# A change to a kernel

A Trainium2 kernel in Tile for eight cores. Each change is traced through the code before it is run; then its result is given, and at the end why.

## The inputs

From the reference program:

~~~python
kernel_name = 'mk_decoder_postln_d1_seqx_r8_f3acb7'
~~~

The reference program's inputs, by name, type and shape, before any split over the cores:

~~~text
x: bfloat16 [4, 256, 256]
ctx_1024: bfloat16 [4, 256, 128]
L0_attn_Wq: bfloat16 [256, 256]
L0_attn_Wk: bfloat16 [256, 256]
L0_attn_Wv: bfloat16 [256, 256]
L0_attn_Wo: bfloat16 [256, 256]
L0_attn_lambda_q1: bfloat16 [8]
L0_attn_lambda_k1: bfloat16 [8]
L0_attn_lambda_q2: bfloat16 [8]
L0_attn_lambda_k2: bfloat16 [8]
L0_attn_subln_weight: bfloat16 [16]
L0_xattn_Wq: bfloat16 [128, 128]
L0_xattn_bq: bfloat16 [128]
L0_xattn_Wk: bfloat16 [128, 128]
L0_xattn_bk: bfloat16 [128]
L0_ffn_w_gate: bfloat16 [1024, 256]
L0_ffn_w_up: bfloat16 [1024, 256]
L0_ffn_w_down: bfloat16 [256, 1024]
~~~

## The kernel

This version passes the check below.

~~~python
import math
import concourse.bass as bass
import concourse.tile as tile
from concourse import mybir
from concourse.libnrt import get_dma_mask_from_physical, logical_to_physical_core_id, PhysicalAddress
F32 = mybir.dt.float32
BF = mybir.dt.bfloat16
I32 = mybir.dt.int32
ALU = mybir.AluOpType
ACTF = mybir.ActivationFunctionType
AX = mybir.AxisListType
ENG = mybir.EngineType
LAMBDA_INIT = 0.8 - 0.6 * math.exp(-0.3 * 12)
EPS = 1e-5
NEG = -30000.0
BIG = 3.4028234e38
GROUP = [list(range(8))]
ARRIVE = [(0, 1, 1), (2, 1, 1), (1, 1, 1), (3, 1, 1)]
def input_shard_spec():
    return {
        "x": (("core_a", "core_b"), None, None),
        "ctx_1024": (("core_a", "core_b"), None, None),
        "L0_ffn_w_gate": (("core_a", "core_b", "hbm"), None),
        "L0_ffn_w_up": (("core_a", "core_b", "hbm"), None),
        "L0_ffn_w_down": (None, ("core_a", "core_b", "hbm")),
    }
def kernel(tc, ins, outs):
    nc = tc.nc
    out = outs[0]
    with (
        tc.tile_pool(name="const", bufs=1) as cp,
        tc.tile_pool(name="work", bufs=1) as wp,
        tc.tile_pool(name="small", bufs=2) as sp,
        tc.tile_pool(name="ps_sc", bufs=2, space=bass.MemoryType.PSUM) as ps_sc,
        tc.tile_pool(name="ps_av", bufs=1, space=bass.MemoryType.PSUM) as ps_av,
        tc.tile_pool(name="ps_ms", bufs=2, space=bass.MemoryType.PSUM) as ps_ms,
        tc.manual_schedule(engines={ENG.PE, ENG.DVE, ENG.Activation, ENG.Pool, ENG.SP}),
    ):
        body(tc, nc, ins, out, cp, wp, sp, ps_sc, ps_av, ps_ms)
def body(tc, nc, ins, out, cp, wp, sp, ps_sc, ps_av, ps_ms):
    V, S, G, PE, SY = nc.vector, nc.scalar, nc.gpsimd, nc.tensor, nc.sync
    def rows(a):
        return a.rearrange("(c p) d -> p c d", p=128)
    def ms(shape, dt=F32):
        return ps_ms.tile(shape, dt, tag="ms", name="ms")
    def sc(shape=(128, 2, 512), dt=F32):
        return ps_sc.tile(list(shape), dt, tag="sc", name="sc")
    PW = ps_av.tile([128, 512], F32, tag="pw", name="pw")
    P0 = ps_av.tile([128, 512], F32, tag="p0", name="p0")
    xin = cp.tile([128, 2, 256], BF, name="xin")
    wk = cp.tile([128, 2, 256], BF, name="wk")
    wq = cp.tile([128, 2, 256], BF, name="wq")
    wv = cp.tile([128, 2, 256], BF, name="wv")
    wo = cp.tile([128, 2, 256], BF, name="wo")
    ctx = cp.tile([128, 2, 128], BF, name="ctx")
    xw = cp.tile([128, 2, 128], BF, name="xw")
    bqk = cp.tile([128, 2], BF, name="bqk")
    b32 = cp.tile([128, 2], F32, name="b32")
    ffl = cp.tile([128, 3, 256], BF, name="ffl")
    lamv = cp.tile([128, 4, 8], BF, name="lamv")
    gcol = cp.tile([128, 1], BF, name="gcol")
    SY.dma_start(out=xin[:], in_=rows(ins["x"][0]))
    S.dma_start(out=wq[:], in_=rows(ins["L0_attn_Wq"][:, :]))
    S.preload_act_table_set("natural_log_exp_and_others")
    for j, n in enumerate(["lambda_q1", "lambda_k1", "lambda_q2", "lambda_k2"]):
        S.dma_start(out=lamv[:, j, :], in_=bass.AP(tensor=ins[f"L0_attn_{n}"], offset=0, ap=[[0, 128], [1, 8]]))
    SY.dma_start(out=wk[:], in_=rows(ins["L0_attn_Wk"][:, :]))
    SY.dma_start(out=wv[:], in_=rows(ins["L0_attn_Wv"][:, :]))
    SY.dma_start(out=ctx[:], in_=rows(ins["ctx_1024"][0]))
    SY.dma_start(out=xw[:, 0, :], in_=ins["L0_xattn_Wq"][:, :])
    SY.dma_start(out=xw[:, 1, :], in_=ins["L0_xattn_Wk"][:, :])
    SY.dma_start(out=bqk[:, 0:1], in_=ins["L0_xattn_bq"][:].unsqueeze(1))
    SY.dma_start(out=bqk[:, 1:2], in_=ins["L0_xattn_bk"][:].unsqueeze(1))
    SY.dma_start(out=ffl[:, 0, :], in_=ins["L0_ffn_w_gate"][:, :])
    SY.dma_start(out=ffl[:, 1, :], in_=ins["L0_ffn_w_up"][:, :])
    SY.dma_start(out=ffl[:, 2, :].rearrange("p (c h) -> p c h", c=2), in_=rows(ins["L0_ffn_w_down"][:, :]))
    SY.dma_start(out=wo[:], in_=rows(ins["L0_attn_Wo"][:, :]))
    SY.dma_start(out=gcol[:], in_=bass.AP(tensor=ins["L0_attn_subln_weight"], offset=0, ap=[[0, 8], [1, 16], [1, 1]]))
    wz = cp.tile([128, 384], BF, name="wz")
    I2 = cp.tile([128, 130], BF, name="I2")
    TR = cp.tile([128, 130], BF, name="TR")
    S_own = cp.tile([128, 64], BF, name="S_own")
    nmk = cp.tile([128, 64], BF, name="nmk")
    msk = cp.tile([128, 64], BF, name="msk")
    dm = cp.tile([128, 4], F32, name="dm")
    CM = cp.tile([128, 2, 256], BF, name="CM")
    ON = cp.tile([128, 128], BF, name="ON")
    one_c = cp.tile([128, 1], BF, name="one_c")
    V.memset(one_c[:], 1.0)
    ip = cp.tile([128, 4], I32, name="ip")
    ik = cp.tile([128, 4], I32, name="ik")
    E0 = [wp.tile([128, 16, 128], BF, name=f"E0_{c}") for c in range(2)]
    E1 = wp.tile([128, 32, 128], BF, name="E1")
    va = wp.tile([128, 2, 16, 17], BF, name="va")
    eps_h = cp.tile([128, 1], F32, name="eps_h")
    eps_2 = cp.tile([128, 1], F32, name="eps_2")
    eps_3 = cp.tile([128, 1], F32, name="eps_3")
    V.memset(wz[:], 0.0)
    V.memset(CM[:], -1.0 / 256.0)
    V.memset(eps_h[:], 16.0 * EPS)
    V.memset(eps_2[:], EPS * EPS)
    V.memset(eps_3[:], EPS)
    pid = G.partition_id()
    par = pid % 2
    G.iota(ip[:], pattern=[[0, 4]], base=0, channel_multiplier=1)
    G.iota(ik[:], pattern=[[1, 4]], base=0, channel_multiplier=0)
    G.memset(I2[:], 1.0)
    G.affine_select(out=I2[:], in_=I2[:], pattern=[[1, 130]], compare_op=ALU.is_equal, fill=0.0, base=0, channel_multiplier=-1)
    G.tensor_copy(out=S_own[:], in_=I2[:, bass.ds(par, 64, step=2)])
    G.memset(TR[:], 0.0)
    G.affine_select(out=TR[:], in_=TR[:], pattern=[[1, 130]], compare_op=ALU.is_ge, fill=NEG, base=0, channel_multiplier=-1)
    G.tensor_copy(out=nmk[:], in_=TR[:, bass.ds(par, 64, step=2)])
    G.tensor_scalar(out=msk[:], in0=nmk[:], scalar1=0.0, scalar2=None, op0=ALU.is_equal)
    G.memset(va[:, :, :, 16:17], 1.0)
    V.memset(E1[:, 0:16, 0:64], 0.0)
    V.memset(E1[:, 16:32, 0:64], 0.0)
    V.memset(ON[:], 1.0 / 256.0)
    for c in range(2):
        V.tensor_tensor(out=CM[:, c, c * 128:(c + 1) * 128], in0=CM[:, c, c * 128:(c + 1) * 128], in1=I2[:, 0:128], op=ALU.add)
    ident = I2[:, 0:128]
    V.tensor_scalar(out=ip[:], in0=ip[:], scalar1=3, scalar2=3, op0=ALU.arith_shift_right, op1=ALU.bitwise_and)
    V.tensor_tensor(out=dm[:], in0=ip[:], in1=ik[:], op=ALU.is_equal)
    V.tensor_scalar(out=dm[:], in0=dm[:], scalar1=8 ** -0.5, scalar2=None, op0=ALU.mult)
    def warm(n, bank, first=False):
        for _ in range(n):
            PE.matmul(bank[:, 288:512], lhsT=wz[:, 0:128], rhs=wz[:, 128:352], start=first, stop=True, skip_group_check=True)
    xT = wp.tile([128, 2, 256], BF, name="xT")
    xoT = wp.tile([128, 2, 128], BF, name="xoT")
    wT = {n: wp.tile([128, 2, 256], BF, name=f"w{n}T") for n in "qkvo"}
    kT = wp.tile([128, 2, 256], BF, name="kT")
    qx = wp.tile([128, 2, 4, 128], BF, name="qx")
    warm(10, PW, True)
    p = sc((128, 2, 256), BF)
    for c in range(2):
        for d in range(2):
            PE.transpose(p[:, d, c * 128:(c + 1) * 128], xin[:, c, d * 128:(d + 1) * 128], ident)
    V.tensor_copy(out=xT[:], in_=p[:])
    p = ms([128, 2, 128])
    for d in range(2):
        for c in range(2):
            PE.matmul(p[:, d, c * 64:(c + 1) * 64], lhsT=xin[:, c, d * 128:(d + 1) * 128], rhs=S_own[:], start=True, stop=True)
    S.copy(out=xoT[:], in_=p[:])
    def wtr(n, src, e, ps, copy):
        for d in range(2):
            PE.transpose(ps[:, d, :], src[:, e, d * 128:(d + 1) * 128], ident)
        copy(out=wT[n][:, :, e * 128:(e + 1) * 128], in_=ps[:])
    def qproj(e, p):
        for d in range(2):
            PE.matmul(p, lhsT=wT["q"][:, d, e * 128:(e + 1) * 128], rhs=xoT[:, d, :], start=d == 0, stop=d == 1)
        V.tensor_tensor(
            out=qx[:, e, :, :],
            in0=p.unsqueeze(1).broadcast_to([128, 4, 128]),
            in1=dm[:].unsqueeze(2).broadcast_to([128, 4, 128]),
            op=ALU.mult,
        )
    def kproj(e, p, copy):
        for d in range(2):
            PE.matmul(p, lhsT=wT["k"][:, d, e * 128:(e + 1) * 128], rhs=xT[:, d, :], start=d == 0, stop=d == 1)
        copy(out=kT[:, e, :], in_=p)
    wtr("q", wq, 0, ms([128, 2, 128], BF), V.tensor_copy)
    wtr("k", wk, 0, sc((128, 2, 128), BF), S.copy)
    wtr("q", wq, 1, ms([128, 2, 128], BF), V.tensor_copy)
    qproj(0, P0[:, 0:128])
    kproj(0, PW[:, 0:256], S.copy)
    lp = cp.tile([128, 2, 8], F32, name="lp")
    ls = cp.tile([128, 2], F32, name="ls")
    V.tensor_tensor(out=lp[:], in0=lamv[:, 0::2, :], in1=lamv[:, 1::2, :], op=ALU.mult)
    wtr("k", wk, 1, ms([128, 2, 128], BF), V.tensor_copy)
    pav = [t[:, 0:272].rearrange("p (u j) -> p u j", j=17) for t in (P0, PW)]
    def bias(p, n):
        for b in range(2):
            PE.matmul(
                p[:, b, 0:n].rearrange("p (k t) -> p k t", k=4)[:, :, 0:64],
                lhsT=ident, rhs=nmk[:].unsqueeze(1).broadcast_to([128, 4, 64]), start=False, stop=True, skip_group_check=True)
    def scores0(c, h, mask):
        p = sc()
        for b in range(2):
            r = 32 * (2 * h + b)
            PE.matmul(p[:, b, :], lhsT=kT[r:r + 32, c, 0:128], rhs=qx[r:r + 32, c, :, :], start=True, stop=mask != "pe", skip_group_check=True)
        if mask == "pe":
            bias(p, 512)
        S.activation(out=E0[c][:, 8 * h:8 * h + 8, :], in_=p[:].rearrange("p g (k t) -> p (g k) t", k=4), func=ACTF.Exp)
    def mask0(c, h, eng):
        md = E0[c][:, 8 * h:8 * h + 8, 0:64]
        eng.tensor_tensor(out=md, in0=md, in1=msk[:].unsqueeze(1).broadcast_to([128, 8, 64]), op=ALU.mult)
    def scores1(h):
        p = sc()
        for c in range(2):
            for b in range(2):
                r = 32 * (2 * h + b)
                PE.matmul(
                    p[:, b, 256 * c:256 * c + 256], lhsT=kT[r:r + 32, c, 128:256], rhs=qx[r:r + 32, c, :, 64:128],
                    start=c == 0, stop=True, skip_group_check=True)
        bias(p, 256)
        S.activation(out=E1[:, 16 * h:16 * h + 16, 64:128], in_=p[:].rearrange("p b (k t) -> p (b k) t", k=8), func=ACTF.Exp)
    def mask1(h, c, eng):
        for b in range(2):
            u = 16 * h + 8 * b + 4 * c
            md = E1[:, u:u + 4, 64:128]
            eng.tensor_tensor(out=md, in0=md, in1=msk[:].unsqueeze(1).broadcast_to([128, 4, 64]), op=ALU.mult)
    def av(c, h):
        for s in range(2):
            for u in range(8 * h, 8 * h + 8):
                E = E0[c][:, u, :] if s == 0 else E1[:, 8 * (u // 4) + 4 * c + u % 4, :]
                PE.matmul(
                    pav[c][:, u, :], lhsT=E, rhs=va[:, s, 8 * c + u // 2, :],
                    start=(s == 0 and u == 0), stop=s == 1, skip_group_check=True)
    ob = wp.tile([128, 16, 16], BF, name="ob")
    onT = wp.tile([128, 2, 128], BF, name="onT")
    dd = wp.tile([128, 16, 16], BF, name="dd")
    hm = wp.tile([128, 16], F32, name="hm")
    nlam = cp.tile([128, 1], F32, name="nlam")
    rden = wp.tile([128, 32], F32, name="rden")
    yb = [wp.tile([128, nb, 2, 256], BF, name=f"yb{g}") for g, (_, _, nb) in enumerate(ARRIVE)]
    ok = wp.tile([128, 64], BF, name="ok")
    cnt = wp.tile([1, 1], F32, name="cnt")
    def diff(src, h0, nh):
        r = rden[:, 2 * h0:2 * (h0 + nh)]
        V.reciprocal(out=r, in_=src[:, :, 16])
        yield
        on = sp.tile([128, 2 * nh, 16], F32, tag=f"on{h0}", name="on")
        V.tensor_tensor(out=on[:], in0=src[:, :, 0:16], in1=r.unsqueeze(2).broadcast_to([128, 2 * nh, 16]), op=ALU.mult)
        yield
        o4 = on[:].rearrange("p (h two) j -> p h two j", two=2)
        d = dd[:, h0:h0 + nh, :]
        V.scalar_tensor_tensor(out=d, in0=o4[:, :, 1, :], scalar=nlam[:], in1=o4[:, :, 0, :], op0=ALU.mult, op1=ALU.add)
        yield
        sq = sp.tile([128, nh, 16], BF, tag=f"sq{h0}", name="sq")
        V.tensor_tensor(out=sq[:], in0=d, in1=d, op=ALU.mult)
        yield
        V.tensor_reduce(out=hm[:, h0:h0 + nh], in_=sq[:], axis=AX.X, op=ALU.add)
        yield
    def hscale(h0, nh):
        m = hm[:, h0:h0 + nh]
        S.activation(out=m, in_=m, func=ACTF.Ln, bias=eps_h[:])
        S.activation(out=m, in_=m, func=ACTF.Exp, scale=-0.5)
    def safe_attention():
        TQ = wp.tile([128, 258], F32, name="TQ")
        M01 = wp.tile([128, 256], I32, name="M01")
        B0 = wp.tile([128, 256], F32, name="B0")
        on = wp.tile([128, 32, 16], F32, name="on_s")
        G.memset(TQ[:], 1.0)
        G.affine_select(out=TQ[:], in_=TQ[:], pattern=[[-1, 258]], compare_op=ALU.is_ge, fill=0.0, base=1, channel_multiplier=2)
        G.tensor_copy(out=M01[:], in_=TQ[:, bass.ds(1 - par, 256)])
        G.tensor_scalar(out=B0[:], in0=M01[:], scalar1=-1.0, scalar2=BIG, op0=ALU.add, op1=ALU.mult)
        gi = wp.tile([128, 4], I32, name="gi")
        gm = wp.tile([128, 4], F32, name="gm")
        G.iota(gi[:], pattern=[[0, 4]], base=0, channel_multiplier=1)
        V.tensor_scalar(out=gi[:], in0=gi[:], scalar1=5, scalar2=None, op0=ALU.arith_shift_right)
        V.tensor_tensor(out=gm[:], in0=gi[:], in1=ik[:], op=ALU.is_equal)
        with tc.For_i(0, 4) as j:
            for g in range(4):
                for kp in range(2):
                    qz = sp.tile([128, 128], BF, tag="qz", name="qz")
                    sA = sp.tile([128, 256], F32, tag="sA", name="sA")
                    sB = sp.tile([128, 256], F32, tag="sB", name="sB")
                    fin = sp.tile([128, 256], I32, tag="fin", name="fin")
                    pe_ = sp.tile([128, 256], F32, tag="pe_", name="pe_")
                    pb = sp.tile([128, 256], BF, tag="pb", name="pb")
                    mt = sp.tile([128, 1], F32, tag="mt", name="mt")
                    dn = sp.tile([128, 1], F32, tag="dn", name="dn")
                    eT = sp.tile([128, 2, 128], BF, tag="eT", name="eT")
                    pS = (PW, P0)[kp][:, 0:256]
                    V.tensor_scalar(
                        out=qz[:], in0=qx[:].rearrange("p c k t -> p (c k) t")[:, bass.ds(2 * j + kp, 1), :].rearrange("p o t -> p (o t)"),
                        scalar1=gm[:, g:g + 1], scalar2=None, op0=ALU.mult)
                    PE.matmul(pS, lhsT=qz[:], rhs=kT[:, bass.ds(j // 2, 1), :].rearrange("p o s -> p (o s)"), start=True, stop=True)
                    V.tensor_copy(out=sA[:], in_=pS)
                    V.tensor_tensor(out=fin[:], in0=sA[:], in1=sA[:], op=ALU.is_equal)
                    V.tensor_tensor(out=fin[:], in0=fin[:], in1=M01[:], op=ALU.mult)
                    V.tensor_scalar(out=sA[:], in0=sA[:], scalar1=BIG, scalar2=-BIG, op0=ALU.min, op1=ALU.max)
                    V.tensor_copy(out=sB[:], in_=B0[:])
                    V.copy_predicated(out=sB[:], mask=fin[:], data=sA[:])
                    V.tensor_reduce(out=mt[:], in_=sB[:], axis=AX.X, op=ALU.max, negate=True)
                    S.activation(out=pe_[:], in_=sB[:], func=ACTF.Exp, bias=mt[:])
                    V.tensor_tensor(out=pe_[:], in0=pe_[:], in1=M01[:], op=ALU.mult)
                    V.tensor_reduce(out=dn[:], in_=pe_[:], axis=AX.X, op=ALU.add)
                    V.reciprocal(out=dn[:], in_=dn[:])
                    V.tensor_scalar(out=pb[:], in0=pe_[:], scalar1=dn[:], scalar2=None, op0=ALU.mult)
                    pt = ms([128, 2, 128], BF)
                    for c in range(2):
                        PE.transpose(pt[:, c, :], pb[:, c * 128:(c + 1) * 128], ident)
                    S.copy(out=eT[:], in_=pt[:])
                    po_ = ms([128, 16])
                    for c in range(2):
                        PE.matmul(
                            po_[:], lhsT=eT[:, c, :],
                            rhs=va[:, c, bass.ds(8 * (j // 2) + (j % 2) + 2 * g, 1), 0:16].rearrange("p o j -> p (o j)"),
                            start=c == 0, stop=c == 1)
                    S.copy(out=on[:, bass.ds(16 * (j // 2) + 2 * (j % 2) + 4 * g + kp, 1), :], in_=po_[:].unsqueeze(1))
        o4 = on[:].rearrange("p (h two) j -> p h two j", two=2)
        V.scalar_tensor_tensor(out=dd[:], in0=o4[:, :, 1, :], scalar=nlam[:], in1=o4[:, :, 0, :], op0=ALU.mult, op1=ALU.add)
        sq = wp.tile([128, 16, 16], BF, name="sq_s")
        V.tensor_tensor(out=sq[:], in0=dd[:], in1=dd[:], op=ALU.mult)
        V.tensor_reduce(out=hm[:], in_=sq[:], axis=AX.X, op=ALU.add)
        hscale(0, 16)
    G.tensor_copy(out=b32[:], in_=bqk[:])
    V.tensor_reduce(out=ls[:], in_=lp[:], axis=AX.X, op=ALU.add)
    S.activation(out=ls[:], in_=ls[:], func=ACTF.Exp)
    G.tensor_tensor(out=nlam[:], in0=ls[:, 1:2], in1=ls[:, 0:1], op=ALU.subtract)
    G.tensor_scalar(out=nlam[:], in0=nlam[:], scalar1=-LAMBDA_INIT, scalar2=None, op0=ALU.add)
    pq = ms([128, 128])
    qproj(1, pq[:])
    scores0(0, 0, None)
    mask0(0, 0, G)
    scores0(0, 1, "pe")
    kproj(1, PW[:, 0:256], V.tensor_copy)
    p = ms([128, 2, 256], BF)
    for c in range(2):
        for d in range(2):
            PE.transpose(p[:, d, c * 128:(c + 1) * 128], wv[:, c, d * 128:(d + 1) * 128], ident)
    V.tensor_copy(out=wT["v"][:], in_=p[:])
    scores1(0)
    mask1(0, 1, G)
    for c in range(2):
        p = ms([128, 256])
        for d in range(2):
            PE.matmul(p[:], lhsT=xT[:, d, c * 128:(c + 1) * 128], rhs=wT["v"][:, d, :], start=d == 0, stop=d == 1)
        V.tensor_copy(out=va[:, c, :, 0:16], in_=p[:].rearrange("p (h j) -> p h j", h=16))
    scores1(1)
    mask1(1, 1, G)
    cT = wp.tile([128, 2, 256], BF, name="cT")
    p = ms([128, 2, 256], BF)
    for c in range(2):
        PE.transpose(p[:, 0, c * 128:(c + 1) * 128], ctx[:, c, :], ident)
    for j in range(2):
        PE.transpose(p[:, 1, j * 128:(j + 1) * 128], xw[:, j, :], ident)
    V.tensor_copy(out=cT[:], in_=p[:])
    scores0(1, 0, "pe")
    xqk = wp.tile([128, 2, 256], BF, name="xqk")
    p = ms([128, 2, 256])
    for j in range(2):
        PE.matmul(p[:, j, :], lhsT=cT[:, 1, j * 128:(j + 1) * 128], rhs=cT[:, 0, :], start=True, stop=True)
    V.tensor_scalar(out=xqk[:, 0, :], in0=p[:, 0, :], scalar1=b32[:, 0:1], scalar2=None, op0=ALU.add)
    V.tensor_scalar(out=xqk[:, 1, :], in0=p[:, 1, :], scalar1=b32[:, 1:2], scalar2=None, op0=ALU.add)
    gs = cp.tile([128, 1], F32, name="gs")
    G.tensor_scalar(out=gs[:], in0=gcol[:], scalar1=(1.0 - LAMBDA_INIT) * 4.0, scalar2=None, op0=ALU.mult)
    av(0, 0)
    scores0(1, 1, "pe")
    pen = ms([128, 2, 256])
    for c in range(2):
        PE.matmul(pen[:, c, :], lhsT=xqk[:, 0, c * 128:(c + 1) * 128], rhs=xqk[:, 1, :], start=True, stop=True)
    nmx = sp.tile([128, 2], F32, name="nmx")
    V.tensor_reduce(out=nmx[:], in_=pen[:], axis=AX.X, op=ALU.max, negate=True)
    av(0, 1)
    av(1, 0)
    xp = wp.tile([128, 2, 256], BF, name="xp")
    xs = sp.tile([128, 2], F32, name="xs")
    for c in range(2):
        S.activation(out=xp[:, c, :], in_=pen[:, c, :], func=ACTF.Exp, bias=nmx[:, c:c + 1], accum_out=xs[:, c:c + 1])
    av(1, 1)
    g0 = diff(pav[0], 0, 8)
    g1 = diff(pav[1], 8, 8)
    next(g0)
    next(g0)
    next(g0)
    next(g1)
    next(g0)
    next(g1)
    next(g0)
    V.reciprocal(out=xs[:], in_=xs[:])
    next(g1)
    next(g1)
    next(g1)
    G.tensor_scalar(out=ok[:, 0:32], in0=rden[:], scalar1=1e-30, scalar2=None, op0=ALU.is_ge)
    G.tensor_scalar(out=ok[:, 32:64], in0=rden[:], scalar1=1e20, scalar2=None, op0=ALU.is_le)
    CS = wp.tile([128, 2, 256], BF, name="CS")
    for c in range(2):
        G.tensor_scalar(out=CS[:, c, :], in0=CM[:, c, :], scalar1=xs[:, c:c + 1], scalar2=None, op0=ALU.mult)
    po = ms([128, 2, 256])
    for e in range(2):
        for c in range(2):
            PE.matmul(po[:, e, :], lhsT=wo[:, c, e * 128:(e + 1) * 128], rhs=CM[:, c, :], start=c == 0, stop=c == 1)
    S.activation(out=wT["o"][:], in_=po[:], func=ACTF.Copy, scale=gs[:])
    mine = wp.tile([128, 768], BF, name="mine")
    wall = wp.tile([128, 8, 768], BF, name="wall")
    p = sc((128, 1024))
    for j in range(4):
        PE.matmul(p[:, j * 128:(j + 1) * 128], lhsT=ffl[:, j // 2, (j % 2) * 128:(j % 2) * 128 + 128], rhs=ident, start=j == 0, stop=j == 3, skip_group_check=True)
    for c in range(2):
        PE.matmul(p[:, 512:768], lhsT=ffl[:, 2, c * 128:(c + 1) * 128], rhs=CM[:, c, :], start=c == 0, stop=c == 1)
    pc = ms([1, 64])
    PE.matmul(pc[:], lhsT=one_c[:], rhs=ok[:], start=True, stop=True)
    jk = wp.tile([1, 64], F32, name="jk")
    S.activation(out=jk[:], in_=pc[:], func=ACTF.Copy, accum_out=cnt[:])
    hscale(0, 16)
    S.copy(out=mine[:], in_=p[:, 0:768])
    with tc.collective(replica_groups=GROUP, shared_outs=[wall[:]], sems=1) as cc:
        inc = cc.remote_dma_broadcast_einops(wall[:], mine[:], remote_sem=cc.sems[0], repeat="R p f -> S p R f")
        cc.wait_inc(cc.sems[0], inc, acquire=[wall[:]])
    p1 = sc((128, 2, 128))
    for n in range(2):
        for d in range(2):
            PE.matmul(p1[:, n, :], lhsT=CM[:, d, n * 128:(n + 1) * 128], rhs=xoT[:, d, :], start=(n == 0 and d == 0), stop=False, skip_group_check=True)
    xaT = wp.tile([128, 2, 256], BF, name="xaT")
    px = ms([128, 2, 256])
    for n in range(2):
        for c in range(2):
            PE.matmul(px[:, n, :], lhsT=xp[:, c, n * 128:(n + 1) * 128], rhs=CS[:, c, :], start=c == 0, stop=c == 1)
    S.copy(out=xaT[:], in_=px[:])
    cv = nc.values_load(cnt[:].bitcast(I32), engines=[ENG.PE, ENG.DVE, ENG.Activation, ENG.Pool, ENG.SP], skip_runtime_bounds_check_because="only compared")
    with tc.If(cv != 0x46000000):
        safe_attention()
    pT = sc((128, 2, 128), BF)
    for c in range(2):
        V.tensor_tensor(
            out=ob[:, 8 * c:8 * c + 8, :], in0=dd[:, 8 * c:8 * c + 8, :],
            in1=hm[:, 8 * c:8 * c + 8].unsqueeze(2).broadcast_to([128, 8, 16]), op=ALU.mult)
    for c in range(2):
        PE.transpose(pT[:, c, :], ob[:, 8 * c:8 * c + 8, :].rearrange("p h j -> p (h j)"), ident)
    V.tensor_copy(out=onT[:], in_=pT[:])
    for c in range(2):
        for n in range(2):
            PE.matmul(p1[:, n, :], lhsT=wT["o"][:, c, n * 128:(n + 1) * 128], rhs=onT[:, c, :], start=False, stop=c == 1 and n == 1, skip_group_check=True)
    c1T = wp.tile([128, 2, 128], BF, name="c1T")
    V.tensor_copy(out=c1T[:], in_=p1[:])
    s1 = wp.tile([128, 2, 128], BF, name="s1")
    s2 = wp.tile([128, 2, 128], BF, name="s2")
    S.activation(out=s1[:], in_=c1T[:], func=ACTF.Square, scale=EPS ** 0.5)
    warm(3, P0)
    p2 = sc()
    for n in range(2):
        PE.matmul(p2[:, n, 0:128], lhsT=ident, rhs=c1T[:, n, :], start=True, stop=False)
    for n in range(2):
        for d in range(2):
            PE.matmul(p2[:, n, 0:128], lhsT=xaT[:, d, n * 128:(n + 1) * 128], rhs=c1T[:, d, :], start=False, stop=d == 1)
    pst = ms([128, 128])
    for d in range(2):
        PE.matmul(pst[:], lhsT=ON[:], rhs=s1[:, d, :], start=d == 0, stop=False)
    warm(2, P0)
    S.activation(out=s2[:], in_=p2[:, :, 0:128], func=ACTF.Square)
    for d in range(2):
        PE.matmul(pst[:], lhsT=ON[:], rhs=s2[:, d, :], start=False, stop=d == 1)
    rs = wp.tile([128, 128], F32, name="rs")
    S.activation(out=rs[:], in_=pst[:], func=ACTF.Ln, bias=eps_2[:])
    S.activation(out=rs[:], in_=rs[:], func=ACTF.Exp, scale=-0.5)
    S.preload_act_table(ACTF.Silu)
    x2T = wp.tile([128, 2, 128], BF, name="x2T")
    V.tensor_tensor(out=x2T[:], in0=p2[:, :, 0:128], in1=rs[:].unsqueeze(1).broadcast_to([128, 2, 128]), op=ALU.mult)
    warm(7, P0)
    for t in yb:
        G.memset(t[:], 0.0)
    hT = wp.tile([128, 8, 128], BF, name="hT")
    sg = wp.tile([128, 8, 128], BF, name="sg")
    pd = P0[:, 0:256]
    for q in range(4):
        if q == 2:
            pgu = [ms([128, 2, 128])[:], ms([128, 2, 128])[:]]
        else:
            t = sc()
            pgu = [t[:, w, 0:256].rearrange("p (r t) -> p r t", r=2) for w in range(2)]
        for w in range(2):
            for r in range(2):
                for d in range(2):
                    PE.matmul(
                        pgu[w][:, r, :],
                        lhsT=wall[:, 2 * q + r, w * 256 + d * 128:w * 256 + (d + 1) * 128],
                        rhs=x2T[:, d, :], start=(d == 0 and r == 0), stop=(d == 1 and r == 1), skip_group_check=True)
        if q == 3:
            for d in range(2):
                PE.matmul(pd, lhsT=x2T[:, d, :], rhs=CM[:, d, :], start=d == 0, stop=False, skip_group_check=True)
        S.activation(out=sg[:, 2 * q:2 * q + 2, :], in_=pgu[0], func=ACTF.Silu)
        V.tensor_tensor(out=hT[:, 2 * q:2 * q + 2, :], in0=sg[:, 2 * q:2 * q + 2, :], in1=pgu[1], op=ALU.mult)
    S.preload_act_table_set("natural_log_exp_and_others")
    for r in range(8):
        PE.matmul(pd, lhsT=hT[:, r, :], rhs=wall[:, r, 512:768], start=False, stop=r == 7, skip_group_check=True)
    junk = wp.tile([128, 256], BF, name="junk")
    ss3 = sp.tile([128, 1], F32, name="ss3")
    S.activation(out=junk[:], in_=pd, func=ACTF.Square, accum_out=ss3[:])
    S.activation(out=ss3[:], in_=ss3[:], func=ACTF.Ln, scale=1.0 / 256.0, bias=eps_3[:])
    S.activation(out=ss3[:], in_=ss3[:], func=ACTF.Exp, scale=-0.5)
    y = wp.tile([128, 256], BF, name="y")
    V.tensor_scalar(out=y[:], in0=pd, scalar1=ss3[:], scalar2=None, op0=ALU.mult)
    with tc.collective(replica_groups=GROUP, shared_outs=[t[:] for t in yb], sems=len(ARRIVE)) as cc:
        for arm in tc.SwitchCoreId([ENG.Pool], n=128):
            rank = arm.logical % 8
            chip = arm.logical - rank
            phys = [logical_to_physical_core_id(chip + r, arm.node_id_4) for r in range(8)]
            dst = PhysicalAddress.from_phys(phys[0], node_id=arm.node_id_4)
            masks = [get_dma_mask_from_physical(a, dst.phys) for a in phys]
            for g, (b0, step, nb) in enumerate(ARRIVE):
                bs = [b0 + step * i for i in range(nb)]
                if rank // 2 in bs:
                    cc.remote_dma(
                        yb[g][:, bs.index(rank // 2), rank % 2, :], y[:], remote_sem=cc.sems[g], pid=dst.pnc, routing_id=dst.rid,
                        dma_engine_mask=masks[rank])
            if rank == 0:
                for g, (b0, step, nb) in enumerate(ARRIVE):
                    n = sum(masks[2 * (b0 + step * i) + q].bit_count() for i in range(nb) for q in range(2))
                    cc.wait_inc(cc.sems[g], n, acquire=[yb[g][:]])
    for g, (b0, step, nb) in enumerate(ARRIVE):
        (SY, S)[g % 2].dma_start(
            out=out[b0:b0 + step * nb:step, :, :].rearrange("b (i q) d -> i b q d", q=2), in_=yb[g][:])
~~~

## The check

Each version is built for the chip and then run in the instruction-level simulator with its race detector on. The run must end, and the outputs must be finite and agree with the reference within bounds. A version can fail by a data race, a semaphore race, a deadlock, NaN or inf, wrong values, a read of memory that it has not written, or a refusal by the build. The simulator fills memory that was never written with NaN and refuses most reads of bytes that still belong to an earlier tile. Tile gives a tile its slot at its first write; tiles of one tag take their slots in the order in which the code first writes them, while other ready work may be reordered; a deadlock over slots is found when the kernel is built.

## Change 1, to the kernel above

~~~diff
--- before.py
+++ after.py
@@ -62,8 +62,6 @@
     SY.dma_start(out=xin[:], in_=rows(ins["x"][0]))
     S.dma_start(out=wq[:], in_=rows(ins["L0_attn_Wq"][:, :]))
     S.preload_act_table_set("natural_log_exp_and_others")
-    for j, n in enumerate(["lambda_q1", "lambda_k1", "lambda_q2", "lambda_k2"]):
-        S.dma_start(out=lamv[:, j, :], in_=bass.AP(tensor=ins[f"L0_attn_{n}"], offset=0, ap=[[0, 128], [1, 8]]))
     SY.dma_start(out=wk[:], in_=rows(ins["L0_attn_Wk"][:, :]))
     SY.dma_start(out=wv[:], in_=rows(ins["L0_attn_Wv"][:, :]))
     SY.dma_start(out=ctx[:], in_=rows(ins["ctx_1024"][0]))
@@ -71,6 +69,8 @@
     SY.dma_start(out=xw[:, 1, :], in_=ins["L0_xattn_Wk"][:, :])
     SY.dma_start(out=bqk[:, 0:1], in_=ins["L0_xattn_bq"][:].unsqueeze(1))
     SY.dma_start(out=bqk[:, 1:2], in_=ins["L0_xattn_bk"][:].unsqueeze(1))
+    for j, n in enumerate(["lambda_q1", "lambda_k1", "lambda_q2", "lambda_k2"]):
+        SY.dma_start(out=lamv[:, j, :], in_=bass.AP(tensor=ins[f"L0_attn_{n}"], offset=0, ap=[[0, 128], [1, 8]]))
     SY.dma_start(out=ffl[:, 0, :], in_=ins["L0_ffn_w_gate"][:, :])
     SY.dma_start(out=ffl[:, 1, :], in_=ins["L0_ffn_w_up"][:, :])
     SY.dma_start(out=ffl[:, 2, :].rearrange("p (c h) -> p c h", c=2), in_=rows(ins["L0_ffn_w_down"][:, :]))
@@ -112,6 +112,9 @@
     G.tensor_copy(out=nmk[:], in_=TR[:, bass.ds(par, 64, step=2)])
     G.tensor_scalar(out=msk[:], in0=nmk[:], scalar1=0.0, scalar2=None, op0=ALU.is_equal)
     G.memset(va[:, :, :, 16:17], 1.0)
+    yb = [wp.tile([128, nb, 2, 256], BF, name=f"yb{g}") for g, (_, _, nb) in enumerate(ARRIVE)]
+    for t in yb:
+        G.memset(t[:], 0.0)
     V.memset(E1[:, 0:16, 0:64], 0.0)
     V.memset(E1[:, 16:32, 0:64], 0.0)
     V.memset(ON[:], 1.0 / 256.0)
@@ -164,7 +167,6 @@
     kproj(0, PW[:, 0:256], S.copy)
     lp = cp.tile([128, 2, 8], F32, name="lp")
     ls = cp.tile([128, 2], F32, name="ls")
-    V.tensor_tensor(out=lp[:], in0=lamv[:, 0::2, :], in1=lamv[:, 1::2, :], op=ALU.mult)
     wtr("k", wk, 1, ms([128, 2, 128], BF), V.tensor_copy)
     pav = [t[:, 0:272].rearrange("p (u j) -> p u j", j=17) for t in (P0, PW)]
     def bias(p, n):
@@ -211,7 +213,6 @@
     hm = wp.tile([128, 16], F32, name="hm")
     nlam = cp.tile([128, 1], F32, name="nlam")
     rden = wp.tile([128, 32], F32, name="rden")
-    yb = [wp.tile([128, nb, 2, 256], BF, name=f"yb{g}") for g, (_, _, nb) in enumerate(ARRIVE)]
     ok = wp.tile([128, 64], BF, name="ok")
     cnt = wp.tile([1, 1], F32, name="cnt")
     def diff(src, h0, nh):
@@ -295,10 +296,6 @@
         V.tensor_reduce(out=hm[:], in_=sq[:], axis=AX.X, op=ALU.add)
         hscale(0, 16)
     G.tensor_copy(out=b32[:], in_=bqk[:])
-    V.tensor_reduce(out=ls[:], in_=lp[:], axis=AX.X, op=ALU.add)
-    S.activation(out=ls[:], in_=ls[:], func=ACTF.Exp)
-    G.tensor_tensor(out=nlam[:], in0=ls[:, 1:2], in1=ls[:, 0:1], op=ALU.subtract)
-    G.tensor_scalar(out=nlam[:], in0=nlam[:], scalar1=-LAMBDA_INIT, scalar2=None, op0=ALU.add)
     pq = ms([128, 128])
     qproj(1, pq[:])
     scores0(0, 0, None)
@@ -310,15 +307,6 @@
         for d in range(2):
             PE.transpose(p[:, d, c * 128:(c + 1) * 128], wv[:, c, d * 128:(d + 1) * 128], ident)
     V.tensor_copy(out=wT["v"][:], in_=p[:])
-    scores1(0)
-    mask1(0, 1, G)
-    for c in range(2):
-        p = ms([128, 256])
-        for d in range(2):
-            PE.matmul(p[:], lhsT=xT[:, d, c * 128:(c + 1) * 128], rhs=wT["v"][:, d, :], start=d == 0, stop=d == 1)
-        V.tensor_copy(out=va[:, c, :, 0:16], in_=p[:].rearrange("p (h j) -> p h j", h=16))
-    scores1(1)
-    mask1(1, 1, G)
     cT = wp.tile([128, 2, 256], BF, name="cT")
     p = ms([128, 2, 256], BF)
     for c in range(2):
@@ -326,7 +314,19 @@
     for j in range(2):
         PE.transpose(p[:, 1, j * 128:(j + 1) * 128], xw[:, j, :], ident)
     V.tensor_copy(out=cT[:], in_=p[:])
-    scores0(1, 0, "pe")
+    V.tensor_tensor(out=lp[:], in0=lamv[:, 0::2, :], in1=lamv[:, 1::2, :], op=ALU.mult)
+    scores1(0)
+    mask1(0, 1, G)
+    for c in range(2):
+        p = ms([128, 256])
+        for d in range(2):
+            PE.matmul(p[:], lhsT=xT[:, d, c * 128:(c + 1) * 128], rhs=wT["v"][:, d, :], start=d == 0, stop=d == 1)
+        V.tensor_copy(out=va[:, c, :, 0:16], in_=p[:].rearrange("p (h j) -> p h j", h=16))
+    V.tensor_reduce(out=ls[:], in_=lp[:], axis=AX.X, op=ALU.add)
+    S.activation(out=ls[:], in_=ls[:], func=ACTF.Exp)
+    G.tensor_tensor(out=nlam[:], in0=ls[:, 1:2], in1=ls[:, 0:1], op=ALU.subtract)
+    G.tensor_scalar(out=nlam[:], in0=nlam[:], scalar1=-LAMBDA_INIT, scalar2=None, op0=ALU.add)
+    scores1(1)
     xqk = wp.tile([128, 2, 256], BF, name="xqk")
     p = ms([128, 2, 256])
     for j in range(2):
@@ -334,6 +334,20 @@
     V.tensor_scalar(out=xqk[:, 0, :], in0=p[:, 0, :], scalar1=b32[:, 0:1], scalar2=None, op0=ALU.add)
     V.tensor_scalar(out=xqk[:, 1, :], in0=p[:, 1, :], scalar1=b32[:, 1:2], scalar2=None, op0=ALU.add)
     gs = cp.tile([128, 1], F32, name="gs")
+    scores0(1, 0, "pe")
+    mine = wp.tile([128, 768], BF, name="mine")
+    wall = wp.tile([128, 8, 768], BF, name="wall")
+    for j in range(4):
+        PE.matmul(PW[:, j * 128:(j + 1) * 128], lhsT=ffl[:, j // 2, (j % 2) * 128:(j % 2) * 128 + 128], rhs=ident, start=j == 0, stop=j == 3, skip_group_check=True)
+    p = ms([128, 256])
+    for c in range(2):
+        PE.matmul(p[:], lhsT=ffl[:, 2, c * 128:(c + 1) * 128], rhs=CM[:, c, :], start=c == 0, stop=c == 1)
+    V.tensor_copy(out=mine[:, 0:512], in_=PW[:])
+    V.tensor_copy(out=mine[:, 512:768], in_=p[:])
+    with tc.collective(replica_groups=GROUP, shared_outs=[wall[:]], sems=1) as cc:
+        inc = cc.remote_dma_broadcast_einops(wall[:], mine[:], remote_sem=cc.sems[0], repeat="R p f -> S p R f")
+        cc.wait_inc(cc.sems[0], inc, acquire=[wall[:]])
+    mask1(1, 1, G)
     G.tensor_scalar(out=gs[:], in0=gcol[:], scalar1=(1.0 - LAMBDA_INIT) * 4.0, scalar2=None, op0=ALU.mult)
     av(0, 0)
     scores0(1, 1, "pe")
@@ -366,42 +380,31 @@
     G.tensor_scalar(out=ok[:, 32:64], in0=rden[:], scalar1=1e20, scalar2=None, op0=ALU.is_le)
     CS = wp.tile([128, 2, 256], BF, name="CS")
     for c in range(2):
-        G.tensor_scalar(out=CS[:, c, :], in0=CM[:, c, :], scalar1=xs[:, c:c + 1], scalar2=None, op0=ALU.mult)
+        V.tensor_scalar(out=CS[:, c, :], in0=CM[:, c, :], scalar1=xs[:, c:c + 1], scalar2=None, op0=ALU.mult)
     po = ms([128, 2, 256])
     for e in range(2):
         for c in range(2):
             PE.matmul(po[:, e, :], lhsT=wo[:, c, e * 128:(e + 1) * 128], rhs=CM[:, c, :], start=c == 0, stop=c == 1)
     S.activation(out=wT["o"][:], in_=po[:], func=ACTF.Copy, scale=gs[:])
-    mine = wp.tile([128, 768], BF, name="mine")
-    wall = wp.tile([128, 8, 768], BF, name="wall")
-    p = sc((128, 1024))
-    for j in range(4):
-        PE.matmul(p[:, j * 128:(j + 1) * 128], lhsT=ffl[:, j // 2, (j % 2) * 128:(j % 2) * 128 + 128], rhs=ident, start=j == 0, stop=j == 3, skip_group_check=True)
-    for c in range(2):
-        PE.matmul(p[:, 512:768], lhsT=ffl[:, 2, c * 128:(c + 1) * 128], rhs=CM[:, c, :], start=c == 0, stop=c == 1)
     pc = ms([1, 64])
     PE.matmul(pc[:], lhsT=one_c[:], rhs=ok[:], start=True, stop=True)
     jk = wp.tile([1, 64], F32, name="jk")
     S.activation(out=jk[:], in_=pc[:], func=ACTF.Copy, accum_out=cnt[:])
     hscale(0, 16)
-    S.copy(out=mine[:], in_=p[:, 0:768])
-    with tc.collective(replica_groups=GROUP, shared_outs=[wall[:]], sems=1) as cc:
-        inc = cc.remote_dma_broadcast_einops(wall[:], mine[:], remote_sem=cc.sems[0], repeat="R p f -> S p R f")
-        cc.wait_inc(cc.sems[0], inc, acquire=[wall[:]])
     p1 = sc((128, 2, 128))
     for n in range(2):
         for d in range(2):
             PE.matmul(p1[:, n, :], lhsT=CM[:, d, n * 128:(n + 1) * 128], rhs=xoT[:, d, :], start=(n == 0 and d == 0), stop=False, skip_group_check=True)
     xaT = wp.tile([128, 2, 256], BF, name="xaT")
-    px = ms([128, 2, 256])
+    px = sc((128, 2, 256))
     for n in range(2):
         for c in range(2):
             PE.matmul(px[:, n, :], lhsT=xp[:, c, n * 128:(n + 1) * 128], rhs=CS[:, c, :], start=c == 0, stop=c == 1)
-    S.copy(out=xaT[:], in_=px[:])
     cv = nc.values_load(cnt[:].bitcast(I32), engines=[ENG.PE, ENG.DVE, ENG.Activation, ENG.Pool, ENG.SP], skip_runtime_bounds_check_because="only compared")
     with tc.If(cv != 0x46000000):
         safe_attention()
-    pT = sc((128, 2, 128), BF)
+    S.copy(out=xaT[:], in_=px[:])
+    pT = ms([128, 2, 128], BF)
     for c in range(2):
         V.tensor_tensor(
             out=ob[:, 8 * c:8 * c + 8, :], in0=dd[:, 8 * c:8 * c + 8, :],
@@ -438,8 +441,6 @@
     x2T = wp.tile([128, 2, 128], BF, name="x2T")
     V.tensor_tensor(out=x2T[:], in0=p2[:, :, 0:128], in1=rs[:].unsqueeze(1).broadcast_to([128, 2, 128]), op=ALU.mult)
     warm(7, P0)
-    for t in yb:
-        G.memset(t[:], 0.0)
     hT = wp.tile([128, 8, 128], BF, name="hT")
     sg = wp.tile([128, 8, 128], BF, name="sg")
     pd = P0[:, 0:256]
~~~

### Trace

1. The hunks in order.
- The four `lamv` loads move from the `S` queue to `SY`, after `bqk`.
- `yb` is created, and memset on `G`, early, after the `va` memset. The old creation and the old memset are dropped.
- The `lp` multiply moves behind the `cT` copy on `V`.
- The `ls` reduce, `ls` Exp and the two `nlam` ops move behind the `va` loop.
- `scores1(0)`, `mask1(0,1)`, the `va` loop and `scores1(1)` go after the `cT` block. `scores0(1,0)` goes after `xqk`.
- `mine`/`wall` and the first collective move before `mask1(1,1,G)` and `av(0,0)`. Gate/up products now go into `PW`, down into an `ms` tile, and the copies go to `V`.
- `CS` moves from `G` to `V`. `px` takes tag `sc` and `pT` takes `ms`. The `xaT` copy moves behind the `If`.

2. Names and first reads. `lamv` is written by `SY.dma_start(out=lamv[:, j, :]...)` and first read by the later `V.tensor_tensor(out=lp[:]...)`. `ls` reads `lp`, and `nlam` reads `ls`. The first `nlam` reader is `diff`, whose generators are advanced after `av(1,1)`; `safe_attention` runs later still. The source `[[0,128],[1,8]]` is a plain broadcast read without cast, and SP may issue it. `mine[:, 0:512]` and `mine[:, 512:768]` together make 768 columns, all written before the broadcast. `wall` has only later readers. `nlam`'s tile is created above all of these lines.

3. `yb`. Do all cores still write it before the output DMA? `for t in yb: G.memset(t[:], 0.0)` covers each [128,1,2,256] tile on every core. Could a late memset on core 0 overwrite an arriving `y`? The memset now stands before the first broadcast on Pool, and the second collective lists `yb` in `shared_outs` with that memset as an earlier local access. A peer's `y` also needs `wall`, whose `wait_inc` counts core 0's share. The handshake's internals are not printed, but the move only enlarges the distance. The tiles add no bytes: four of 1 KiB per partition existed before.

4. PSUM capacity. `ps_sc` takes 2 slots of 4 KiB (4 banks), `ps_av` 2 banks and `ps_ms` 2 banks, which is 8 of 8. `px` is 2×256×4 = 2048 bytes, one bank, inside the 4 KiB `sc` slot. `pT` is 2×128×2 = 512 bytes. The new `ms([128,256])` is 1 KiB. All fit.

5. `PW`, the riskiest alteration. Earlier use is `kproj(1, PW[:, 0:256], V.tensor_copy)`, whose read is traced before the new matmuls, so the first new write waits on it. For j=0, `start` clears the bank's bits; the Trainium skill's PSUM page says a starting matmul clears the bits of the whole 2 KiB bank but no data. For j=1,2,3 the columns 128..511 then have clear bits and are overwritten. That gives four correct products. Next, does `av(1,0)` collide with the copy? `pav[1]` is a view of `PW`, and `V.tensor_copy(out=mine[:, 0:512], in_=PW[:])` precedes it in code, so the write waits. Its first matmul, s=0 and u=0, starts again, so stale gate sums are not added. `av(0,*)` uses `P0`. Stale data in columns 272..511 of `PW` has no later reader.

6. `ms` ring. From the wv block on, first writes in order are wv, cT, va c=0, va c=1, xqk, down, pen, po, pc. With two slots, pen needs xqk's slot, freed by the two `V.tensor_scalar` lines; po needs down's slot, freed by the `mine[:, 512:768]` copy; pc needs pen's slot, freed by `nmx` and the two Exp activations, both earlier in code. `pT` then needs a slot after the `If`; the tiles of `safe_attention` are read by `S.copy` in each trip. For trip one, (g,kp)=(0,0), `pt` is copied to `eT` and `po_` to `on`; the middle and last trips repeat this. Both slots are again free. Nothing waits on a later line.

7. `sc` ring. From scores0(0,0) on, the order is scores0(0,0), scores0(0,1), scores1(0), scores1(1), scores0(1,0), scores0(1,1), p1, px, p2, then gate/up tiles. p1 and px occupy both slots across the `If`. Does `safe_attention` ask for `sc`? It uses `PW`, `P0` and `ms` only. After it, pT is in `ms`, so it does not need px released. p2 follows the `c1T` line in code; its slot can be px's, freed by `S.copy(out=xaT[:], in_=px[:])`, which stands ahead of `s1` on `S`. p1 is freed by the `c1T` copy, and q=0 takes that slot; q=1 takes p2's after `x2T`. This might have closed into a cycle had pT stayed in `sc` ahead of the copy; it does not.

8. Queue cycles around the early collective. Pool reaches it after `mask1(0,1,G)` and `nlam`. `nlam` needs the `ls` Exp on `S`, which needs the `ls` reduce on `V`, which follows the `va` copies; those need `PE` products placed before `scores1(1)`. `PE` at `scores1(1)` needs a slot freed by scores0(0,1)'s Exp, which sits ahead of the `ls` Exp on `S`. `mine` needs `PE` after `scores0(1,0)`, whose slot is freed by scores1(0)'s Exp. No input comes from after the collective, so every core can send; Pool's wait, if placed there, ends.

9. Masks. `mask1(1,1,G)` now follows the collective. It changes E1 entries 20..23 and 28..31. `av(1,1)` reads u=8..15, i.e. 8·2+4+0..3 and 8·3+4+0..3: exactly those, and later in code. `av(0,1)` reads 16..19 and 24..27, masked through `bias(p, 256)`. `av(1,0)` reads 4..7 and 12..15, masked by `mask1(0,1,G)`. All causal halves stay masked.

10. `CS` on `V`. `V.reciprocal(out=xs[:]...)` is traced earlier, so the scalar read waits for it. The operands are SBUF, all starting at partition 0, and `CM` is written early. The skill's Vector page warns that program order alone does not make such a read safe; Tile adds the wait because it traces the dependency. `px[:, 1, :]` starts after the n=0 group is finished, so clearing its bits loses nothing. `p1` lies in another slot, so its open sum survives the `If`.

11. Weighing. No step leaves an unordered access, a slot cycle or an unwritten read. The riskiest new access is `PW` holding gate/up sums between `kproj(1)` and `av(1,0)`; the traced `mine[:, 0:512]` copy and the `start` at u=0 close it. The remaining doubt is in the unprinted collective handshake. The forecast is a pass.

Verdict before the run: it passes the check (chance of passing: 86 in 100).

### Result

The version passed the check.

## Why change 1 passed

A near version deadlocked:

~~~text
concourse.bass_interp.DeadlockException: Deadlock detected!
Tile ms_537 (needed by I-488, BassTileConditionalBlock from kernel.py::404) is waiting for a slot of tag 'ms' (without tag= or offset=, a tile's tag is its name) of pool 'ps_ms' (bufs=2); only 1 of that tag's slots is held (by ms_476), but this control-flow block can't start until as many are free as its body uses.
If the tiles on a line above must be live at the same time, raise bufs= for their tag or give some of them another tag.
Core 0, ins I-768, InstTensorCopy from kernel.py::406 deadlocked waiting for instruction I-488, BassTileConditionalBlock from kernel.py::404 to start in instruction I-768
[cut]
~~~

From that version to this one:

~~~diff
--- before.py
+++ after.py
@@ -397,5 +397,5 @@
             PE.matmul(p1[:, n, :], lhsT=CM[:, d, n * 128:(n + 1) * 128], rhs=xoT[:, d, :], start=(n == 0 and d == 0), stop=False, skip_group_check=True)
     xaT = wp.tile([128, 2, 256], BF, name="xaT")
-    px = ms([128, 2, 256])
+    px = sc((128, 2, 256))
     for n in range(2):
         for c in range(2):
@@ -405,5 +405,5 @@
         safe_attention()
     S.copy(out=xaT[:], in_=px[:])
-    pT = sc((128, 2, 128), BF)
+    pT = ms([128, 2, 128], BF)
     for c in range(2):
         V.tensor_tensor(
~~~

The place most easily broken is `px`, which now stays live across `with tc.If(cv != 0x46000000)` because `S.copy(out=xaT[:], in_=px[:])` moved behind the block. Inside it, `safe_attention` writes `pt` and `po_` through `ms`, a tag with two slots.

The message states the deciding rule: a control-flow block cannot start until as many slots of the tag are free as its body uses. In the near version `px = ms([128, 2, 256])` held one. The message names the holder as ms_476 and the waiting block as I-488, at line 404. The InstTensorCopy I-768, at line 406, waits for I-488; by the line numbers of the diff above, line 406 is `S.copy(out=xaT[:], in_=px[:])`, so the held tile is `px`. The block needs the slot and the copy that frees it comes after the block, so neither can go first.

Here `px = sc((128, 2, 256))` prevents that. The block's body uses no `sc` tile, so `px` and `p1` may fill both `sc` slots across it. The last two `ms` tiles before it, `po` and `pc`, are read by activations that precede the block in code.

`pT = ms([128, 2, 128], BF)` follows the block and finds `ms` free. In the kernel before change 1 the copy stood ahead of `tc.If`, which protected `px` in `ms`.

On a chip. No chip run of this version is shown, and a pass in the simulator leaves that open.

The trace in hindsight. Step 7 decided it: "It uses `PW`, `P0` and `ms` only" is what lets `px` live across the block. The trace did not state the rule that the block needs its `ms` slots free at its start; step 6 checked only that they are free afterwards.

Step 7 also says a cycle might have closed "had pT stayed in `sc` ahead of the copy". Neither version has that order: the `xaT` copy precedes `pT` in both, and the shown cycle came from `px` in `ms`.

Step 8's "Pool's wait, if placed there" was a guess: by default `cc.wait_inc` executes nothing and holds no engine; later users of `wall` wait for the count. The pass also settles, for the simulator, the doubt over the unprinted handshake.

To carry over. When a change moves a PSUM tile's last read behind a `tc.If`, compare the tag that tile holds with the tags the block's body writes, and count whether enough slots are free at the block's start.
